# A change to a kernel

A Trainium2 kernel in raw Bass. Each change is traced through the code before it is run; then its result is given, and at the end why.

## The inputs

From the reference program:

~~~python
kernel_name = 'mk_hybrid_d1_jaxref_r8_28cec6'
~~~

The reference program's inputs, by name, type and shape:

~~~text
L0_attn_a_x: float32 [4, 512, 256]
L0_attn_a_w_y: float32 [256, 256]
L0_attn_a_b_y: float32 [256]
L0_attn_a_w_x: float32 [256, 256]
L0_attn_a_b_x: float32 [256]
L0_attn_a_conv_w: float32 [4, 256]
L0_attn_a_conv_b: float32 [256]
L0_attn_a_a_param: float32 [256]
L0_attn_a_w_ig: float32 [256, 256]
L0_attn_a_b_ig: float32 [256]
L0_attn_a_w_ag: float32 [256, 256]
L0_attn_a_b_ag: float32 [256]
L0_attn_a_w_out: float32 [256, 256]
L0_attn_a_b_out: float32 [256]
L0_attn_b_wq: float32 [256, 256]
L0_attn_b_wk: float32 [256, 256]
L0_attn_b_wv: float32 [256, 256]
L0_attn_b_tau: float32 [1]
L0_attn_b_nu: float32 [1]
L0_ffn_gate_w: float32 [16, 256]
L0_ffn_w1: float32 [16, 256, 176]
L0_ffn_w2: float32 [16, 176, 256]
L0_ffn_sw1: float32 [1, 256, 176]
L0_ffn_sw2: float32 [1, 176, 256]
~~~

## The kernel

This version passes the check below. Parts that the changes do not touch are left out, as marked.

~~~python
from contextlib import ExitStack
import concourse.bass as bass
import numpy as np
from concourse import mybir
ALU = mybir.AluOpType
ACT = mybir.ActivationFunctionType
F32 = mybir.dt.float32
F32R = mybir.dt.float32r
BF16 = mybir.dt.bfloat16
U32 = mybir.dt.uint32
AX_X = mybir.AxisListType.X
P = 128
B, T, D = 4, 512, 256
KD = D // P
TT = T // P
L = 256
TAPS = 4
E, H, TOPK = 16, 176, 2
G = 4
GS = E // G
NCH = -(-(E + 1) * H // P)
NROUTED = E * H // P
HID = NCH * P
assert E * H == NROUTED * P
HEADS, HD = 16, 16
HH = HEADS // 2
HP = HH // 2
HW = HH * HD
PAIR = 2
LN_EPS = 1e-5
L2_EPS = 1e-8
TOP_EPS = 1e-20
NEG = -1.0e30
NVEC = 10
(V_BY, V_BX, V_CB, V_AP, V_BIG, V_BAG, V_CW) = range(7)
MATS_A = 5
M_Y, M_X, M_IG, M_AG, M_OUT = range(MATS_A)
class Count:
    def __init__(self):
        self.n = {}
    def next(self, name, by=1):
        self.n[name] = self.n.get(name, 0) + by
        return self.n[name]
    def before(self, name):
        n = self.n.get(name, 0)
        self.n[name] = n + 1
        return n
def weave(main, n_main, side, n_side):
    done = 0
    for i in range(n_main):
        next(main)
        while done * n_main < (i + 1) * n_side:
            next(side)
            done += 1
    for rest in (main, side):
        assert next(rest, "end") == "end"
def run_all(steps):
    for _ in steps:
        pass
def hybrid_kernel(nc, x, mats_a, w_qkv, gate_w, w1, w2, vecs, b_out, tau, nu, sel, out):
    ctx = ExitStack()
    with ctx:
        def sb(name, shape, dt=F32, on=ctx):
            return on.enter_context(nc.sbuf_tensor(name, shape, dt))
        sems = []
        def sem(name):
            s = ctx.enter_context(nc.semaphore(name))
            sems.append(s)
            return s
        banks = [ctx.enter_context(nc.psum_tensor(f"bank{i}", [P, 512], F32)) for i in range(8)]
# ... lines 71 to 87 left out
        phalf = sb("phalf", [P, 3 * HH])
        taub = sb("taub", [P, 1])
# ... lines 90 to 92 left out
        def clear_all():
            for s in sems:
                nc.sync.sem_clear(s)
            nc.all_engine_barrier()
        QA = B
# ... lines 98 to 100 left out
            def sba(name, shape, dt=F32):
                return sb(name, shape, dt, a_ctx)
# ... lines 103 to 109 left out
            def v(which, m):
                return vec[:, 2 * which + m:2 * which + m + 1]
# ... lines 112 to 120 left out
                    def _(sp):
                        sp.dma_start(vec[:, :], vecs).then_inc(p_v, 16)
                        for kk in range(KD):
                            sp.dma_start(stage_a[:, kk, :], mats_a[kk * P:(kk + 1) * P, :]).then_inc(p_wa, 16)
                        for kk in range(KD):
                            sp.dma_start(stage_q[:, kk, :], w_qkv[kk * P:(kk + 1) * P, :]).then_inc(p_q, 16)
                        for kk in range(KD):
                            sp.dma_start(stage_g[:, kk, :], gate_w[kk * P:(kk + 1) * P, :]).then_inc(p_g, 16)
                        sp.dma_start(boutb[:, :], b_out.rearrange("(o d) -> o d", o=1).broadcast_to([P, D])).then_inc(p_b, 16)
                        sp.dma_start(taub[:, :], tau.rearrange("(o d) -> o d", o=1).broadcast_to([P, 1])).then_inc(p_b, 16)
                        sp.dma_start(nub[:, :], nu.rearrange("(o d) -> o d", o=1).broadcast_to([P, 1])).then_inc(p_b, 16)
                        sp.wait_ge(p_b, 48)
# ... lines 133 to 152 left out
                    def _(act):
                        act.wait_ge(p_v, 16)
                        act.activation(sp1[:, :], vec[:, 2 * V_AP:2 * V_AP + 2], ACT.Abs).then_inc(p_act, 1)
                        act.wait_ge(p_act, 1)
                        act.activation(sp2[:, :], sp1[:, :], ACT.Exp, scale=-1.0).then_inc(p_act, 1)
                        act.wait_ge(p_act, 2)
                        act.wait_ge(p_id, 5)
                        act.activation(sp1[:, :], sp2[:, :], ACT.Ln, bias=one[:, :]).then_inc(p_act, 1)
                        act.wait_ge(p_q, 16 * KD)
                        act.activation(wqkv[0][:, :, :], stage_q[:, :, :], ACT.Copy).then_inc(p_hi, 1)
                        act.wait_ge(p_g, 16 * KD)
                        act.activation(gw[0][:, :, :], stage_g[:, :, :], ACT.Copy).then_inc(p_hi, 1)
                    @block.vector
                    def _(dve):
                        for kk in range(KD):
                            dve.wait_ge(p_wa, 16 * KD)
                            dve.tensor_copy(wa[0][:, kk, :], stage_a[:, kk, :]).then_inc(p_self, 1)
                            dve.wait_ge(p_self, 2 * kk + 1)
                            dve.tensor_tensor(wa[1][:, kk, :], stage_a[:, kk, :], wa[0][:, kk, :].bitcast(F32),
                                              ALU.subtract).then_inc(p_self, 1)
                        dve.wait_ge(p_act, 3)
                        dve.scalar_tensor_tensor(out=nsp[:, :], in0=vec[:, 2 * V_AP:2 * V_AP + 2], scalar=0.0,
                                                 in1=sp1[:, :], op0=ALU.max, op1=ALU.add).then_inc(p_self, 1)
                        dve.wait_ge(p_self, 2 * KD + 1)
                        dve.tensor_scalar(nsp[:, :], nsp[:, :], -8.0, None, ALU.mult).then_inc(p_self, 1)
# ... lines 178 to 200 left out
                    def _(sp):
                        sp.dma_start(xs[:, :, :], x_rows[bass.ds(it, 1), :, :, :].rearrange("o p t d -> (o p) t d")).then_inc(a_x, 16)
                        for kk in range(KD):
                            sp.dma_start(st1[:, kk, :], w1[kk * P:(kk + 1) * P, bass.ds(it * W1Q, W1Q)]).then_inc(a_w1, 16)
                        sp.dma_start(st2[:, :, :], w2.rearrange("(q c p) d -> q p c d", p=P, q=QA)[bass.ds(it, 1), :, :, :]
                                     .rearrange("o p c d -> (o p) c d")).then_inc(a_w2, 16)
                        sp.wait_ge(a_xsum, TT)
                        sp.dma_start(out_rows[bass.ds(it, 1), :, :, :].rearrange("o p t d -> (o p) t d"), xs[:, :, :]).then_inc(a_out, 16)
                        sp.wait_ge(a_out, 16)
# ... lines 210 to 258 left out
                        def link(ins):
                            ins.then_inc(a_self, 1)
                            dve.wait_ge(a_self, n.next("self"))
# ... lines 262 to 314 left out
                        def product(bank, mat, m, hi, lo):
                            for kk in range(KD):
                                w = [wa[i][:, kk, mat * L + m * P:mat * L + (m + 1) * P] for i in range(2)]
                                pe.matmul(bank, w[0], hi[:, kk, :], start=(kk == 0), stop=False)
                                pe.matmul(bank, w[1], hi[:, kk, :], start=False, stop=False)
                                last = pe.matmul(bank, w[0], lo[:, kk, :], start=False, stop=(kk == KD - 1))
                            return last
# ... lines 322 to 342 left out
        Z, CWB, ACC, SC, TP, OV = banks[0], banks[1], banks[2:4], banks[4:6], banks[6], banks[7]
        xs = sb("xs", [P, PAIR, TT, D])
        big = sb("big", [P, TT * D])
        xn = big[:, :].rearrange("p (t d) -> p t d", t=TT)
        yT = big[:, :].rearrange("p (m t) -> p m t", m=KD)
        th = sb("th", [P, 2, T])
        tv = sb("tv", [P, 2, T])
        tvh = sb("tvh", [P, 2, T], F32R)
        tvl = sb("tvl", [P, 2, T], F32R)
        cT = [sb(f"cT{b}", [P, T], F32R) for b in range(PAIR)]
        score = sb("score", [P, TT, G, GS])
        pmx = sb("pmx", [P, TT, G, 2])
        pmn = sb("pmn", [P, TT, G, 2])
        gsum = sb("gsum", [P, TT, G])
        gbest = sb("gbest", [P, TT, G])
        gcmp = sb("gcmp", [P, TT, G, G])
        gcm2 = sb("gcm2", [P, TT, G, G])
        tri = sb("tri", [P, G, G])
        iot = sb("iot", [P, E])
        top8 = sb("top8", [P, TT, 8])
        idx8 = sb("idx8", [P, TT, 8], U32)
        idxf = sb("idxf", [P, TT, TOPK])
        wsum = sb("wsum", [P, TT])
        wtop = sb("wtop", [P, TT, TOPK])
        cw = sb("cw", [P, TT, E])
        cw2 = sb("cw2", [P, TT, E])
        cc = sb("cc", [P, TT, P], F32R)
        sq = sb("sq", [P, 2, 3 * HW])
        nrm = sb("nrm", [P, 3 * HH])
        nrt = sb("nrt", [P, 3 * HH])
        qkn = sb("qkn", [P, 2 * HW])
        stq = sb("stq", [P, HH, 4, HD], F32R)
        stk = sb("stk", [P, HH, 4, HD], F32R)
        qT = sb("qT", [P, HP, T], F32R)
        kT = sb("kT", [P, HP, T], F32R)
        vt = sb("vt", [P, TT, HW])
        pr = sb("pr", [P, 2, T])
        prT = sb("prT", [P, 2, T])
        nmax = sb("nmax", [P, 2])
        den = sb("den", [P, 2, HH])
        rden = sb("rden", [P, HH])
        ov = sb("ov", [P, HW])
        UNITS = [(qt, h) for qt in range(TT) for h in range(HH)]
        NU = len(UNITS)
        N_EXPERTS = 3 * (NCH + 1)
        N_LN, N_ROUTE, N_FIN = 6, 8, 4
        N_HALF = TT + 2 + NU + 4
        X_EXPERTS, X_ATTENTION = 2, 2 * TT
        def evacuates(u):
            return "dve" if u % 3 == 2 else "act"
        (x_in, x_out, c_sel, c_pool, self_dve, self_pool, ln_stats, rstd_ok, xn_ok, xt_ps, xt_hi, xt_lo, rt_ps,
         rt_exp, comb_ok, ct_ps, ct_ok, z_full, tanh_ok, z_used, c_full, t_ok, th_ok, tl_ok, o_done, acc_out,
         fin_ps, x_upd, qkv_ps, sq_ok, nrm_ok, nrt_ok, qkv_used, qk_ok, sh_ok, st_ok, stT_ps, qkT_ok, sc_ps,
         max_ok, p_ok, pT_ps, pT_ok, pv_ps, ov_free) = (
            sem(name) for name in (
                "x_in", "x_out", "c_sel", "c_pool", "self_dve", "self_pool", "ln_stats", "rstd_ok", "xn_ok",
                "xt_ps", "xt_hi", "xt_lo", "rt_ps", "rt_exp", "comb_ok", "ct_ps", "ct_ok", "z_full", "tanh_ok",
                "z_used", "c_full", "t_ok", "th_ok", "tl_ok", "o_done", "acc_out", "fin_ps", "x_upd", "qkv_ps",
                "sq_ok", "nrm_ok", "nrt_ok", "qkv_used", "qk_ok", "sh_ok", "st_ok", "stT_ps", "qkT_ok", "sc_ps",
                "max_ok", "p_ok", "pT_ps", "pT_ok", "pv_ps", "ov_free"))
        SELC = NROUTED * P // 4
        assert SELC <= TT * D
        with nc.Block() as block:
            @block.gpsimd
            def _(pool):
                pool.memset(tri[:, :, :], 1.0).then_inc(c_pool, 1)
                pool.memset(cc[:, :, :].bitcast(F32), 0.0).then_inc(c_pool, 1)
                pool.iota(iot[:, :], pattern=[[1, E]], base=0, channel_multiplier=0,
                          allow_small_or_imprecise_dtypes=True).then_inc(c_pool, 1)
                pool.wait_ge(c_pool, 3)
                pool.affine_select(out=tri[:, :, :], in_=tri[:, :, :], compare_op=ALU.is_gt, fill=0.0,
                                   base=0, pattern=[[1, G], [-1, G]], channel_multiplier=0).then_inc(c_pool, 1)
            @block.sync
            def _(sp):
                for j in range(4):
                    sp.wait_ge(c_sel, j + 1)
                    sp.dma_start(big[0:2 * E, 0:SELC], sel[:, j * SELC:(j + 1) * SELC]).then_inc(x_in, 16)
            @block.vector
            def _(dve):
                dve.memset(big[:, :], 0.0).then_inc(c_sel, 1)
                for j in range(4):
                    dve.wait_ge(x_in, 16 * (j + 1))
                    dve.tensor_copy(selr[:, j * SELC:(j + 1) * SELC], big[:, 0:SELC]).then_inc(c_sel, 1)
        clear_all()
        def round_of_two(norm, route, experts, finish, half):
            def attention(b):
                yield from finish(b)
                yield from norm(b)
                yield from half(b, 0)
                yield from half(b, 1)
                yield from norm(b)
                yield from route(b)
            def norm_route(b):
                yield from norm(b)
                yield from route(b)
            n_attention = N_FIN + 2 * N_LN + 2 * N_HALF + N_ROUTE
            for _ in norm_route(0):
                pass
            weave(experts(0), N_EXPERTS, norm_route(1), N_LN + N_ROUTE)
            weave(experts(1), N_EXPERTS, attention(0), n_attention)
            weave(experts(0), N_EXPERTS, attention(1), n_attention)
            weave(experts(1), N_EXPERTS, finish(0), N_FIN)
            for _ in finish(1):
                pass
        with nc.Fori(0, B // PAIR) as it:
            with nc.Block() as block:
                @block.sync
                def _(sp):
                    for b in range(PAIR):
                        sp.dma_start(xs[:, b, :, :], out_rows[bass.ds(it * PAIR + b, 1), :, :, :]
                                     .rearrange("o p t d -> (o p) t d")).then_inc(x_in, 16)
                    for b in range(PAIR):
                        sp.wait_ge(x_upd, PAIR * (X_EXPERTS + X_ATTENTION) + (b + 1) * X_EXPERTS)
                        sp.dma_start(out_rows[bass.ds(it * PAIR + b, 1), :, :, :].rearrange("o p t d -> (o p) t d"),
                                     xs[:, b, :, :]).then_inc(x_out, 16)
                    sp.wait_ge(x_out, 16 * PAIR)
                @block.tensor
                def _(pe):
                    n = Count()
                    def split_product(o, a, b, start, stop):
                        pe.matmul(o, a[0], b[0], start=start, stop=False)
                        pe.matmul(o, a[1], b[0], start=False, stop=False)
                        return pe.matmul(o, a[0], b[1], start=False, stop=stop)
                    def norm(b):
                        for _ in range(3):
                            yield
                        pe.wait_ge(xn_ok, n.next("xn", TT))
                        for kk in range(KD):
                            for t in range(TT):
                                last = pe.transpose(SC[kk][:, t * P:(t + 1) * P], xn[:, t, kk * P:(kk + 1) * P], ident[:, :])
                            last.then_inc(xt_ps, 1)
                            yield
                        pe.wait_ge(xt_lo, n.next("xt_lo", KD))
                        yield
# ... lines 477 to 491 left out
                    def experts(b):
                        pe.wait_ge(ct_ok, n.next("ct"))
                        inst = n.before("experts")
                        for c in range(NCH + 1):
                            g = inst * NCH + c
                            if c < NCH:
                                hid = slice(c * P, (c + 1) * P)
                                if g:
                                    pe.wait_ge(z_used, g)
                                for kk in range(KD):
                                    last = split_product(Z[:, :], (w1h[:, kk, hid], w1l[:, kk, hid]),
                                                         (xTh[b][:, kk, :], xTl[b][:, kk, :]), kk == 0, kk == KD - 1)
                                last.then_inc(z_full, 1)
                            if c < NROUTED:
                                if g:
                                    pe.wait_ge(t_ok, g)
                                pe.matmul(CWB[:, :], selr[:, c * P:(c + 1) * P], cT[b][:, :], start=True, stop=True).then_inc(c_full, 1)
                            yield
                            if c >= 1:
                                if c == 1 and inst:
                                    pe.wait_ge(acc_out, KD * inst)
                                pe.wait_ge(th_ok, g)
                                pe.wait_ge(tl_ok, g)
                            for m in range(KD):
                                if c >= 1:
                                    k = (g - 1) % 2
                                    last = split_product(ACC[m][:, :], (w2h[:, c - 1, m * P:(m + 1) * P], w2l[:, c - 1, m * P:(m + 1) * P]),
                                                         (tvh[:, k, :], tvl[:, k, :]), c == 1, c == NCH)
                                    if m == KD - 1:
                                        last.then_inc(o_done, 1)
                                yield
                    def finish(b):
                        yield
                        pe.wait_ge(acc_out, n.next("acc", KD))
                        for j in range(2):
                            for t in range(2):
                                for kk in range(KD):
                                    last = pe.transpose(SC[j][:, t * D + kk * P:t * D + (kk + 1) * P],
                                                        yT[:, kk, (2 * j + t) * P:(2 * j + t + 1) * P], ident[:, :])
                            last.then_inc(fin_ps, 1)
                            yield
                        yield
                    def half(b, hf):
                        cols = slice(hf * 3 * HW, (hf + 1) * 3 * HW)
                        for t in range(TT + 2):
                            if t < TT:
                                if t >= 2:
                                    pe.wait_ge(qkv_used, n.n.get("qkv_used", 0) + t - 1)
                                tok = slice(t * P, (t + 1) * P)
                                for kk in range(KD):
                                    last = split_product(SC[t % 2][:, 0:3 * HW], (xTh[b][:, kk, tok], xTl[b][:, kk, tok]),
                                                         (wqkv[0][:, kk, cols], wqkv[1][:, kk, cols]), kk == 0, kk == KD - 1)
                                last.then_inc(qkv_ps, 1)
                            if t >= 2:
                                pe.wait_ge(st_ok, n.next("st", 2))
                                k = n.n.get("qkT", 0) + 2 * (t - 2)
                                if k:
                                    pe.wait_ge(qkT_ok, k)
                                for bank, st in ((TP, stq), (OV, stk)):
                                    rows = st[:, :, :, :].bitcast(F32).rearrange("p (j h) f d -> p j (h f d)", h=2)
                                    if bank is OV and t == 2 and n.n.get("ov", 0):
                                        pe.wait_ge(ov_free, n.n["ov"])
                                    for j in range(HP):
                                        last = pe.transpose(bank[:, j * P:(j + 1) * P], rows[:, j, :], ident[:, :])
                                    last.then_inc(stT_ps, 1)
                            yield
                        n.next("qkv_used", TT)
                        pe.wait_ge(qkT_ok, n.next("qkT", 2 * TT))
                        for u in range(NU + 4):
                            if 3 <= u < NU + 3:
                                qt, h = UNITS[u - 3]
                                pe.wait_ge(pT_ok, n.next("pT"))
                                if h == 0 and n.before("ov"):
                                    pe.wait_ge(ov_free, n.n["ov"] - 1)
                                for j in range(qt + 1):
                                    last = pe.matmul(OV[:, h * HD:(h + 1) * HD], prT[:, (u - 3) % 2, j * P:(j + 1) * P],
                                                     vt[:, j, h * HD:(h + 1) * HD], start=(j == 0), stop=(j == qt))
                                last.then_inc(pv_ps, 1)
                            if 2 <= u < NU + 2:
                                qt, h = UNITS[u - 2]
                                pe.wait_ge(p_ok, n.next("p"))
                                for j in range(qt + 1):
                                    last = pe.transpose(TP[:, j * P:(j + 1) * P], pr[:, u % 2, j * P:(j + 1) * P], ident[:, :])
                                last.then_inc(pT_ps, 1)
                            if u < NU:
                                qt, h = UNITS[u]
                                w = (qt + 1) * P
                                r = slice((h % 2) * 64, (h % 2) * 64 + 64)
                                pe.matmul(SC[u % 2][:, 0:w], qT[r, h // 2, qt * P:(qt + 1) * P], kT[r, h // 2, 0:w],
                                          start=True, stop=False)
                                pe.matmul(SC[u % 2][:, w - P:w], identb[:, :], maskb[:, :], start=False, stop=True).then_inc(sc_ps, 1)
                            yield
                    round_of_two(norm, route, experts, finish, half)
                @block.scalar
                def _(act):
                    n = Count()
                    def norm(b):
                        for _ in range(3):
                            yield
                        for kk in range(KD):
                            act.wait_ge(xt_ps, n.next("xt"))
                            act.activation(xTh[b][:, kk, :], SC[kk][:, :], ACT.Copy).then_inc(xt_hi, 1)
                            yield
                        yield
                    def route(b):
                        act.wait_ge(rt_ps, n.next("rt"))
                        act.activation(score[:, :, :, :].rearrange("p t g e -> p (t g e)"), TP[:, 0:TT * E], ACT.Exp,
                                       scale=-1.0).then_inc(rt_exp, 1)
                        for _ in range(N_ROUTE - 2):
                            yield
                        act.wait_ge(ct_ps, n.next("ct"))
                        act.activation(cT[b][:, :], TP[:, :], ACT.Copy).then_inc(ct_ok, 1)
                        yield
                        yield
                    def experts(b):
                        for c in range(NCH + 1):
                            if c < NCH:
                                g = n.before("z")
                                act.wait_ge(z_full, g + 1)
                                if g >= 2:
                                    act.wait_ge(t_ok, g - 1)
                                act.activation(th[:, g % 2, :], Z[:, :], ACT.Tanh, scale=0.5).then_inc(tanh_ok, 1)
                            yield
                            yield
                            yield
                    def finish(b):
                        act.wait_ge(o_done, n.next("fin", NCH))
                        act.activation(yT[:, 0, :], ACC[0][:, :], ACT.Copy).then_inc(acc_out, 1)
                        for _ in range(N_FIN):
                            yield
                    def half(b, hf):
                        for t in range(TT + 2):
                            if t < TT:
                                act.wait_ge(qkv_ps, n.next("qkv"))
                                act.activation(sq[:, t % 2, :], SC[t % 2][:, 0:3 * HW], ACT.Square).then_inc(sq_ok, 1)
                            if t >= 2:
                                for bank, dst in ((TP, qT), (OV, kT)):
                                    act.wait_ge(stT_ps, n.next("stT"))
                                    act.activation(dst[:, :, (t - 2) * P:(t - 1) * P],
                                                   bank[:, :].rearrange("p (j q) -> p j q", j=HP), ACT.Copy).then_inc(qkT_ok, 1)
                            yield
                        for u in range(NU + 4):
                            if u < NU:
                                qt, h = UNITS[u]
                                w = (qt + 1) * P
                                act.wait_ge(max_ok, n.next("max"))
                                act.activation(pr[:, u % 2, 0:w], SC[u % 2][:, 0:w], ACT.Exp, bias=nmax[:, u % 2:u % 2 + 1],
                                               accum_out=den[:, qt % 2, h:h + 1]).then_inc(p_ok, 1)
                            if 2 <= u < NU + 2:
                                qt, h = UNITS[u - 2]
                                k = n.next("pT")
                                if evacuates(u - 2) == "act":
                                    act.wait_ge(pT_ps, k)
                                    act.activation(prT[:, u % 2, 0:(qt + 1) * P], TP[:, 0:(qt + 1) * P], ACT.Copy).then_inc(pT_ok, 1)
                            yield
                    round_of_two(norm, route, experts, finish, half)
                @block.gpsimd
                def _(pool):
                    n = Count()
                    def norm(b):
                        pool.wait_ge(ln_stats, n.next("ln", TT))
                        pool.tensor_scalar(vare[:, :], mv[:, :, 1], LN_EPS, None, ALU.add).then_inc(self_pool, 1)
                        pool.wait_ge(self_pool, n.next("self"))
                        pool.tensor_tensor(rstd[:, :], vare[:, :], mhalf[:, :], ALU.pow).then_inc(rstd_ok, 1)
                        for _ in range(N_LN):
                            yield
                    def route(b):
                        for _ in range(N_ROUTE):
                            yield
                    def experts(b):
                        for c in range(NCH + 1):
                            if c < NCH:
                                g = n.before("t")
                                pool.wait_ge(t_ok, g + 1)
                                if g >= 2:
                                    pool.wait_ge(o_done, g - 1)
                                pool.tensor_copy(tvh[:, g % 2, :], tv[:, g % 2, :]).then_inc(th_ok, 1)
                                pool.wait_ge(th_ok, g + 1)
                                pool.tensor_tensor(tvl[:, g % 2, :], tv[:, g % 2, :], tvh[:, g % 2, :].bitcast(F32),
                                                   ALU.subtract).then_inc(tl_ok, 1)
                            yield
                            yield
                            yield
                    def finish(b):
                        for _ in range(N_FIN):
                            yield
                    def half(b, hf):
                        for t in range(TT + 2):
                            if t < TT:
                                pool.wait_ge(nrm_ok, n.next("nrm"))
                                pool.tensor_tensor(nrt[:, :], nrm[:, :], phalf[:, :], ALU.pow).then_inc(nrt_ok, 1)
                            yield
                        for u in range(NU + 4):
                            yield
                    round_of_two(norm, route, experts, finish, half)
                @block.vector
                def _(dve):
                    n = Count()
                    def link(ins):
                        ins.then_inc(self_dve, 1)
                        dve.wait_ge(self_dve, n.next("self"))
                    def norm(b):
                        if n.n.get("upd", 0):
                            dve.wait_ge(x_upd, n.n["upd"])
                        else:
                            dve.wait_ge(x_in, 16 * PAIR)
# ... lines 698 to 702 left out
                        for t in range(TT):
                            dve.tensor_scalar(xn[:, t, :], xs[:, b, t, :], mv[:, t, 0:1], rstd[:, t:t + 1],
                                              ALU.subtract, ALU.mult).then_inc(xn_ok, 1)
                        yield
                        yield
# ... lines 708 to 713 left out
                    def route(b):
# ... lines 715 to 761 left out
                        link(dve.tensor_copy(cc[:, :, 0:E], cw[:, :, :]))
                        dve.tensor_tensor(cc[:, :, E:2 * E], cw[:, :, :], cc[:, :, 0:E].bitcast(F32), ALU.subtract).then_inc(comb_ok, 1)
                        for _ in range(N_ROUTE - 4):
                            yield
                    def experts(b):
                        for c in range(NCH + 1):
                            if c < NCH:
                                g = n.before("z")
                                k = g % 2
                                dve.wait_ge(tanh_ok, g + 1)
                                dve.scalar_tensor_tensor(out=th[:, k, :], in0=th[:, k, :], scalar=1.0, in1=Z[:, :],
                                                         op0=ALU.add, op1=ALU.mult).then_inc(z_used, 1)
                                dve.wait_ge(z_used, g + 1)
                                if g >= 2:
                                    dve.wait_ge(tl_ok, g - 1)
                                if c < NROUTED:
                                    dve.wait_ge(c_full, n.next("c"))
                                    dve.tensor_tensor(tv[:, k, :], th[:, k, :], CWB[:, :], ALU.mult).then_inc(t_ok, 1)
                                else:
                                    dve.tensor_scalar(tv[:, k, :], th[:, k, :], 0.5, None, ALU.mult).then_inc(t_ok, 1)
                            yield
                            yield
                            yield
                    def finish(b):
                        dve.wait_ge(o_done, n.next("fin", NCH))
                        dve.tensor_copy(yT[:, 1, :], ACC[1][:, :]).then_inc(acc_out, 1)
                        yield
                        for j in range(2):
                            dve.wait_ge(fin_ps, n.next("fin_ps"))
                            rows = xs[:, b, 2 * j:2 * j + 2, :].rearrange("p t d -> p (t d)")
                            dve.tensor_tensor(rows, SC[j][:, :], rows, ALU.add).then_inc(x_upd, 1)
                            n.next("upd")
                            yield
                        yield
                    def half(b, hf):
                        for t in range(TT + 2):
                            if t < TT:
                                dve.wait_ge(sq_ok, n.next("sq"))
                                dve.tensor_reduce(nrm[:, :], sq[:, t % 2, :].rearrange("p (h d) -> p h d", d=HD),
                                                  AX_X, ALU.add).then_inc(nrm_ok, 1)
                                dve.wait_ge(nrt_ok, n.next("nrt"))
                                link(dve.tensor_scalar(nrt[:, :], nrt[:, :], L2_EPS, None, ALU.add))
                                link(dve.reciprocal(nrt[:, :], nrt[:, :]))
                                link(dve.tensor_scalar(nrt[:, 0:HH], nrt[:, 0:HH], taub[:, 0:1], None, ALU.mult))
                                src = SC[t % 2][:, 0:3 * HW].rearrange("p (h d) -> p h d", d=HD)
                                inv = nrt[:, :].unsqueeze(2).broadcast_to([P, 3 * HH, HD])
                                link(dve.tensor_tensor(qkn[:, :].rearrange("p (h d) -> p h d", d=HD),
                                                       src[:, 0:2 * HH, :], inv[:, 0:2 * HH, :], ALU.mult))
                                dve.tensor_tensor(vt[:, t, :].rearrange("p (h d) -> p h d", d=HD),
                                                  src[:, 2 * HH:, :], inv[:, 2 * HH:, :], ALU.mult).then_inc(qkv_used, 1)
                                k = n.n.get("stT", 0) + 2 * t
                                if k:
                                    dve.wait_ge(stT_ps, k)
                                for st, first, step, c in ((stq, (0, 1), 2, 0), (stk, (0, 2), 1, HW)):
                                    rows = qkn[:, c:c + HW].rearrange("p (h d) -> p h d", d=HD)
                                    both = rows.unsqueeze(2).broadcast_to([P, HH, 2, HD])
                                    hi = st[:, :, first[0]:first[0] + step + 1:step, :]
                                    lo = st[:, :, first[1]:first[1] + step + 1:step, :]
                                    link(dve.tensor_copy(hi, both))
                                    dve.tensor_tensor(lo, both, hi.bitcast(F32), ALU.subtract).then_inc(st_ok, 1)
                            yield
                        n.next("stT", 2 * TT)
                        for u in range(NU + 4):
                            if u < NU:
                                qt, h = UNITS[u]
                                dve.wait_ge(sc_ps, n.next("sc"))
                                dve.tensor_reduce(nmax[:, u % 2:u % 2 + 1], SC[u % 2][:, 0:(qt + 1) * P], AX_X, ALU.max,
                                                  negate=True).then_inc(max_ok, 1)
                            if 2 <= u < NU + 2:
                                qt, h = UNITS[u - 2]
                                k = n.next("pT")
                                if evacuates(u - 2) == "dve":
                                    dve.wait_ge(pT_ps, k)
                                    dve.tensor_copy(prT[:, u % 2, 0:(qt + 1) * P], TP[:, 0:(qt + 1) * P]).then_inc(pT_ok, 1)
                            if u >= 3:
                                k = n.n.get("pv", 0) + u - 2
                                if u < NU + 3 and UNITS[u - 3][1] == HH - 1:
                                    qt = UNITS[u - 3][0]
                                    dve.wait_ge(pv_ps, k)
                                    link(dve.reciprocal(rden[:, :], den[:, qt % 2, :]))
                                    link(dve.tensor_scalar(rden[:, :], rden[:, :], nub[:, 0:1], None, ALU.mult))
                                    dve.tensor_tensor(ov[:, :].rearrange("p (h d) -> p h d", d=HD),
                                                      OV[:, 0:HW].rearrange("p (h d) -> p h d", d=HD),
                                                      rden[:, :].unsqueeze(2).broadcast_to([P, HH, HD]), ALU.mult).then_inc(ov_free, 1)
                                    dve.wait_ge(ov_free, n.next("ov"))
                                    rows = xs[:, b, qt, hf * HW:(hf + 1) * HW]
                                    dve.tensor_tensor(rows, rows, ov[:, :], ALU.add).then_inc(x_upd, 1)
                                    n.next("upd")
                            yield
                        n.next("pv", NU)
                    round_of_two(norm, route, experts, finish, half)
            clear_all()
def kernel(**inputs):
# ... lines 855 to 867 left out
    rows = [a[pre + k] for k in ("b_y", "b_x", "conv_b", "a_param", "b_ig", "b_ag")] + list(a[pre + "conv_w"])
    vecs = np.stack(rows).reshape(NVEC, 2, P).transpose(2, 0, 1).reshape(P, NVEC * 2)
    sel = np.tile(np.repeat(np.eye(E, dtype=np.float32), H, axis=1), (2, 1))
# ... lines 871 to 876 left out
    args = [nc.dram_tensor(k, v.shape, mybir.dt.from_np(v.dtype), kind="ExternalInput").ap() for k, v in arrays.items()]
    out = nc.dram_tensor("out", (B, T, D), F32, kind="ExternalOutput").ap()
# ... lines 879 to 882 left out
~~~

## The check

Each version is built for the chip and then run in the instruction-level simulator with its race detector on. The run must end, and the outputs must be finite and agree with the reference within bounds. A version can fail by a data race, a semaphore race, a deadlock, NaN or inf, wrong values, a read of memory that it has not written, or a refusal by the build. The simulator fills memory that was never written with NaN and refuses most reads of bytes that still belong to an earlier tile.

## Change 1, to the kernel above

~~~diff
--- before.py
+++ after.py
@@ -8,6 +8,7 @@
 F32R = mybir.dt.float32r
 BF16 = mybir.dt.bfloat16
 U32 = mybir.dt.uint32
+I32 = mybir.dt.int32
 AX_X = mybir.AxisListType.X
 P = 128
 B, T, D = 4, 512, 256
@@ -345,18 +346,19 @@
         big = sb("big", [P, TT * D])
         xn = big[:, :].rearrange("p (t d) -> p t d", t=TT)
         yT = big[:, :].rearrange("p (m t) -> p m t", m=KD)
+        spare = big[:, TT * D // 2:]
+        pmx, pmn = (spare[:, i * TT * G * 2:(i + 1) * TT * G * 2].rearrange("p (t g e) -> p t g e", t=TT, g=G) for i in range(2))
+        gcmp, gcm2 = (spare[:, (i + 1) * TT * G * G:(i + 2) * TT * G * G].rearrange("p (t g e) -> p t g e", t=TT, g=G) for i in range(2))
+        cw, cw2 = (spare[:, (i + 3) * TT * E:(i + 4) * TT * E].rearrange("p (t e) -> p t e", t=TT) for i in range(2))
+        ov = big[:, 0:HW]
         th = sb("th", [P, 2, T])
         tv = sb("tv", [P, 2, T])
         tvh = sb("tvh", [P, 2, T], F32R)
         tvl = sb("tvl", [P, 2, T], F32R)
         cT = [sb(f"cT{b}", [P, T], F32R) for b in range(PAIR)]
         score = sb("score", [P, TT, G, GS])
-        pmx = sb("pmx", [P, TT, G, 2])
-        pmn = sb("pmn", [P, TT, G, 2])
         gsum = sb("gsum", [P, TT, G])
         gbest = sb("gbest", [P, TT, G])
-        gcmp = sb("gcmp", [P, TT, G, G])
-        gcm2 = sb("gcm2", [P, TT, G, G])
         tri = sb("tri", [P, G, G])
         iot = sb("iot", [P, E])
         top8 = sb("top8", [P, TT, 8])
@@ -364,41 +366,40 @@
         idxf = sb("idxf", [P, TT, TOPK])
         wsum = sb("wsum", [P, TT])
         wtop = sb("wtop", [P, TT, TOPK])
-        cw = sb("cw", [P, TT, E])
-        cw2 = sb("cw2", [P, TT, E])
         cc = sb("cc", [P, TT, P], F32R)
-        sq = sb("sq", [P, 2, 3 * HW])
-        nrm = sb("nrm", [P, 3 * HH])
-        nrt = sb("nrt", [P, 3 * HH])
-        qkn = sb("qkn", [P, 2 * HW])
+        raw = sb("raw", [P, TT, 3 * HW])
+        nrm = sb("nrm", [P, TT, 3 * HH])
+        nrt = sb("nrt", [P, TT, 3 * HH])
+        nry = sb("nry", [P, TT, 3 * HH])
+        vt = raw[:, :, 2 * HW:]
         stq = sb("stq", [P, HH, 4, HD], F32R)
         stk = sb("stk", [P, HH, 4, HD], F32R)
         qT = sb("qT", [P, HP, T], F32R)
         kT = sb("kT", [P, HP, T], F32R)
-        vt = sb("vt", [P, TT, HW])
         pr = sb("pr", [P, 2, T])
+        sq = pr[:, :, 0:3 * HW]
         prT = sb("prT", [P, 2, T])
         nmax = sb("nmax", [P, 2])
         den = sb("den", [P, 2, HH])
         rden = sb("rden", [P, HH])
-        ov = sb("ov", [P, HW])
         UNITS = [(qt, h) for qt in range(TT) for h in range(HH)]
         NU = len(UNITS)
         N_EXPERTS = 3 * (NCH + 1)
         N_LN, N_ROUTE, N_FIN = 6, 8, 4
-        N_HALF = TT + 2 + NU + 4
+        N_PREP = 2 * TT + 5
+        N_HALF = N_PREP + NU + 4
         X_EXPERTS, X_ATTENTION = 2, 2 * TT
         def evacuates(u):
             return "dve" if u % 3 == 2 else "act"
         (x_in, x_out, c_sel, c_pool, self_dve, self_pool, ln_stats, rstd_ok, xn_ok, xt_ps, xt_hi, xt_lo, rt_ps,
          rt_exp, comb_ok, ct_ps, ct_ok, z_full, tanh_ok, z_used, c_full, t_ok, th_ok, tl_ok, o_done, acc_out,
-         fin_ps, x_upd, qkv_ps, sq_ok, nrm_ok, nrt_ok, qkv_used, qk_ok, sh_ok, st_ok, stT_ps, qkT_ok, sc_ps,
+         fin_ps, x_upd, qkv_ps, sq_ok, raw_ok, st_ok, stT_ps, qkT_ok, sc_ps,
          max_ok, p_ok, pT_ps, pT_ok, pv_ps, ov_free) = (
             sem(name) for name in (
                 "x_in", "x_out", "c_sel", "c_pool", "self_dve", "self_pool", "ln_stats", "rstd_ok", "xn_ok",
                 "xt_ps", "xt_hi", "xt_lo", "rt_ps", "rt_exp", "comb_ok", "ct_ps", "ct_ok", "z_full", "tanh_ok",
                 "z_used", "c_full", "t_ok", "th_ok", "tl_ok", "o_done", "acc_out", "fin_ps", "x_upd", "qkv_ps",
-                "sq_ok", "nrm_ok", "nrt_ok", "qkv_used", "qk_ok", "sh_ok", "st_ok", "stT_ps", "qkT_ok", "sc_ps",
+                "sq_ok", "raw_ok", "st_ok", "stT_ps", "qkT_ok", "sc_ps",
                 "max_ok", "p_ok", "pT_ps", "pT_ok", "pv_ps", "ov_free"))
         SELC = NROUTED * P // 4
         assert SELC <= TT * D
@@ -533,29 +534,32 @@
                         yield
                     def half(b, hf):
                         cols = slice(hf * 3 * HW, (hf + 1) * 3 * HW)
-                        for t in range(TT + 2):
-                            if t < TT:
+                        for i in range(N_PREP):
+                            if i < TT:
+                                t = i
                                 if t >= 2:
-                                    pe.wait_ge(qkv_used, n.n.get("qkv_used", 0) + t - 1)
+                                    pe.wait_ge(raw_ok, n.n.get("raw", 0) + t - 1)
                                 tok = slice(t * P, (t + 1) * P)
                                 for kk in range(KD):
                                     last = split_product(SC[t % 2][:, 0:3 * HW], (xTh[b][:, kk, tok], xTl[b][:, kk, tok]),
                                                          (wqkv[0][:, kk, cols], wqkv[1][:, kk, cols]), kk == 0, kk == KD - 1)
                                 last.then_inc(qkv_ps, 1)
-                            if t >= 2:
+                            if i == TT:
+                                n.next("raw", TT)
+                            if i >= TT + 5:
+                                t = i - TT - 5
                                 pe.wait_ge(st_ok, n.next("st", 2))
-                                k = n.n.get("qkT", 0) + 2 * (t - 2)
+                                k = n.n.get("qkT", 0) + 2 * t
                                 if k:
                                     pe.wait_ge(qkT_ok, k)
                                 for bank, st in ((TP, stq), (OV, stk)):
                                     rows = st[:, :, :, :].bitcast(F32).rearrange("p (j h) f d -> p j (h f d)", h=2)
-                                    if bank is OV and t == 2 and n.n.get("ov", 0):
+                                    if bank is OV and t == 0 and n.n.get("ov", 0):
                                         pe.wait_ge(ov_free, n.n["ov"])
                                     for j in range(HP):
                                         last = pe.transpose(bank[:, j * P:(j + 1) * P], rows[:, j, :], ident[:, :])
                                     last.then_inc(stT_ps, 1)
                             yield
-                        n.next("qkv_used", TT)
                         pe.wait_ge(qkT_ok, n.next("qkT", 2 * TT))
                         for u in range(NU + 4):
                             if 3 <= u < NU + 3:
@@ -612,6 +616,11 @@
                                     act.wait_ge(t_ok, g - 1)
                                 act.activation(th[:, g % 2, :], Z[:, :], ACT.Tanh, scale=0.5).then_inc(tanh_ok, 1)
                             yield
+                            if c < NCH:
+                                act.wait_ge(t_ok, g + 1)
+                                if g >= 2:
+                                    act.wait_ge(o_done, g - 1)
+                                act.activation(tvh[:, g % 2, :], tv[:, g % 2, :], ACT.Copy).then_inc(th_ok, 1)
                             yield
                             yield
                     def finish(b):
@@ -620,14 +629,16 @@
                         for _ in range(N_FIN):
                             yield
                     def half(b, hf):
-                        for t in range(TT + 2):
-                            if t < TT:
+                        for i in range(N_PREP):
+                            if i < TT:
                                 act.wait_ge(qkv_ps, n.next("qkv"))
-                                act.activation(sq[:, t % 2, :], SC[t % 2][:, 0:3 * HW], ACT.Square).then_inc(sq_ok, 1)
-                            if t >= 2:
+                                act.activation(sq[:, i % 2, :], SC[i % 2][:, 0:3 * HW], ACT.Square).then_inc(sq_ok, 1)
+                                act.activation(raw[:, i, :], SC[i % 2][:, 0:3 * HW], ACT.Copy).then_inc(raw_ok, 1)
+                            if i >= TT + 5:
+                                t = i - TT - 5
                                 for bank, dst in ((TP, qT), (OV, kT)):
                                     act.wait_ge(stT_ps, n.next("stT"))
-                                    act.activation(dst[:, :, (t - 2) * P:(t - 1) * P],
+                                    act.activation(dst[:, :, t * P:(t + 1) * P],
                                                    bank[:, :].rearrange("p (j q) -> p j q", j=HP), ACT.Copy).then_inc(qkT_ok, 1)
                             yield
                         for u in range(NU + 4):
@@ -659,29 +670,13 @@
                         for _ in range(N_ROUTE):
                             yield
                     def experts(b):
-                        for c in range(NCH + 1):
-                            if c < NCH:
-                                g = n.before("t")
-                                pool.wait_ge(t_ok, g + 1)
-                                if g >= 2:
-                                    pool.wait_ge(o_done, g - 1)
-                                pool.tensor_copy(tvh[:, g % 2, :], tv[:, g % 2, :]).then_inc(th_ok, 1)
-                                pool.wait_ge(th_ok, g + 1)
-                                pool.tensor_tensor(tvl[:, g % 2, :], tv[:, g % 2, :], tvh[:, g % 2, :].bitcast(F32),
-                                                   ALU.subtract).then_inc(tl_ok, 1)
-                            yield
-                            yield
+                        for _ in range(N_EXPERTS):
                             yield
                     def finish(b):
                         for _ in range(N_FIN):
                             yield
                     def half(b, hf):
-                        for t in range(TT + 2):
-                            if t < TT:
-                                pool.wait_ge(nrm_ok, n.next("nrm"))
-                                pool.tensor_tensor(nrt[:, :], nrm[:, :], phalf[:, :], ALU.pow).then_inc(nrt_ok, 1)
-                            yield
-                        for u in range(NU + 4):
+                        for _ in range(N_HALF):
                             yield
                     round_of_two(norm, route, experts, finish, half)
                 @block.vector
@@ -772,8 +767,6 @@
                                 dve.scalar_tensor_tensor(out=th[:, k, :], in0=th[:, k, :], scalar=1.0, in1=Z[:, :],
                                                          op0=ALU.add, op1=ALU.mult).then_inc(z_used, 1)
                                 dve.wait_ge(z_used, g + 1)
-                                if g >= 2:
-                                    dve.wait_ge(tl_ok, g - 1)
                                 if c < NROUTED:
                                     dve.wait_ge(c_full, n.next("c"))
                                     dve.tensor_tensor(tv[:, k, :], th[:, k, :], CWB[:, :], ALU.mult).then_inc(t_ok, 1)
@@ -781,6 +774,10 @@
                                     dve.tensor_scalar(tv[:, k, :], th[:, k, :], 0.5, None, ALU.mult).then_inc(t_ok, 1)
                             yield
                             yield
+                            if c < NCH:
+                                dve.wait_ge(th_ok, g + 1)
+                                dve.tensor_tensor(tvl[:, k, :], tv[:, k, :], tvh[:, k, :].bitcast(F32),
+                                                  ALU.subtract).then_inc(tl_ok, 1)
                             yield
                     def finish(b):
                         dve.wait_ge(o_done, n.next("fin", NCH))
@@ -794,31 +791,44 @@
                             yield
                         yield
                     def half(b, hf):
-                        for t in range(TT + 2):
-                            if t < TT:
+                        def heads(ap):
+                            return ap.rearrange("p (h d) -> p h d", d=HD)
+                        def stack(t):
+                            dve.wait_ge(raw_ok, n.n["raw"])
+                            link(dve.tensor_tensor(heads(raw[:, t, :]), heads(raw[:, t, :]),
+                                                   nrt[:, t, :].unsqueeze(2).broadcast_to([P, 3 * HH, HD]), ALU.mult))
+                            k = n.n.get("stT", 0) + 2 * t
+                            if k:
+                                dve.wait_ge(stT_ps, k)
+                            for st, first, step, c in ((stq, (0, 1), 2, 0), (stk, (0, 2), 1, HW)):
+                                both = heads(raw[:, t, c:c + HW]).unsqueeze(2).broadcast_to([P, HH, 2, HD])
+                                hi = st[:, :, first[0]:first[0] + step + 1:step, :]
+                                lo = st[:, :, first[1]:first[1] + step + 1:step, :]
+                                link(dve.tensor_copy(hi, both))
+                                dve.tensor_tensor(lo, both, hi.bitcast(F32), ALU.subtract).then_inc(st_ok, 1)
+                        n.next("raw", TT)
+                        for i in range(N_PREP):
+                            if i < TT:
                                 dve.wait_ge(sq_ok, n.next("sq"))
-                                dve.tensor_reduce(nrm[:, :], sq[:, t % 2, :].rearrange("p (h d) -> p h d", d=HD),
-                                                  AX_X, ALU.add).then_inc(nrm_ok, 1)
-                                dve.wait_ge(nrt_ok, n.next("nrt"))
-                                link(dve.tensor_scalar(nrt[:, :], nrt[:, :], L2_EPS, None, ALU.add))
-                                link(dve.reciprocal(nrt[:, :], nrt[:, :]))
-                                link(dve.tensor_scalar(nrt[:, 0:HH], nrt[:, 0:HH], taub[:, 0:1], None, ALU.mult))
-                                src = SC[t % 2][:, 0:3 * HW].rearrange("p (h d) -> p h d", d=HD)
-                                inv = nrt[:, :].unsqueeze(2).broadcast_to([P, 3 * HH, HD])
-                                link(dve.tensor_tensor(qkn[:, :].rearrange("p (h d) -> p h d", d=HD),
-                                                       src[:, 0:2 * HH, :], inv[:, 0:2 * HH, :], ALU.mult))
-                                dve.tensor_tensor(vt[:, t, :].rearrange("p (h d) -> p h d", d=HD),
-                                                  src[:, 2 * HH:, :], inv[:, 2 * HH:, :], ALU.mult).then_inc(qkv_used, 1)
-                                k = n.n.get("stT", 0) + 2 * t
-                                if k:
-                                    dve.wait_ge(stT_ps, k)
-                                for st, first, step, c in ((stq, (0, 1), 2, 0), (stk, (0, 2), 1, HW)):
-                                    rows = qkn[:, c:c + HW].rearrange("p (h d) -> p h d", d=HD)
-                                    both = rows.unsqueeze(2).broadcast_to([P, HH, 2, HD])
-                                    hi = st[:, :, first[0]:first[0] + step + 1:step, :]
-                                    lo = st[:, :, first[1]:first[1] + step + 1:step, :]
-                                    link(dve.tensor_copy(hi, both))
-                                    dve.tensor_tensor(lo, both, hi.bitcast(F32), ALU.subtract).then_inc(st_ok, 1)
+                                link(dve.tensor_reduce(nrm[:, i, :], heads(sq[:, i % 2, :]), AX_X, ALU.add))
+                                if i == TT - 1:
+                                    link(dve.tensor_scalar(nry[:, :, :].bitcast(I32), nrm[:, :, :].bitcast(I32), 1, None,
+                                                           ALU.arith_shift_right))
+                                    link(dve.tensor_scalar(nry[:, :, :].bitcast(I32), nry[:, :, :].bitcast(I32), -1.0,
+                                                           float(0x5F3759DF), ALU.mult, ALU.add))
+                            elif i < TT + 4:
+                                if i < TT + 3:
+                                    link(dve.tensor_tensor(nrt[:, :, :], nry[:, :, :], nry[:, :, :], ALU.mult))
+                                    link(dve.tensor_tensor(nrt[:, :, :], nrt[:, :, :], nrm[:, :, :], ALU.mult))
+                                    link(dve.tensor_scalar(nrt[:, :, :], nrt[:, :, :], -0.5, 1.5, ALU.mult, ALU.add))
+                                    link(dve.tensor_tensor(nry[:, :, :], nry[:, :, :], nrt[:, :, :], ALU.mult))
+                                else:
+                                    link(dve.tensor_tensor(nrt[:, :, :], nry[:, :, :], nrm[:, :, :], ALU.mult))
+                                    link(dve.tensor_scalar(nrt[:, :, :], nrt[:, :, :], L2_EPS, None, ALU.add))
+                                    link(dve.reciprocal(nrt[:, :, :], nrt[:, :, :]))
+                                    link(dve.tensor_scalar(nrt[:, :, 0:HH], nrt[:, :, 0:HH], taub[:, 0:1], None, ALU.mult))
+                            if TT + 4 <= i < 2 * TT + 4:
+                                stack(i - TT - 4)
                             yield
                         n.next("stT", 2 * TT)
                         for u in range(NU + 4):
~~~

### Trace

1. Hunks in order.
- `I32` is added.
- `pmx, pmn, gcmp, gcm2, cw, cw2` become views of `spare`, the upper half of `big`; `ov = big[:, 0:HW]`.
- `sq` becomes `pr[:, :, 0:3 * HW]`; `raw` replaces `qkn` and supplies `vt`; `nrm/nrt/nry` hold all four tiles. `N_PREP` is added.
- Semaphores `nrm_ok, nrt_ok, qkv_used, qk_ok, sh_ok` go; `raw_ok` comes.
- PE `half`: the wait on `qkv_used` becomes one on `raw_ok`, and the transposes move to `i >= TT + 5`.
- ACT `experts` takes over `tvh`; ACT `half` writes `sq` and then `raw`.
- Pool loses `tvh`, `tvl` and the pow of `half`.
- DVE `experts` takes over `tvl` and drops its `tl_ok` wait. DVE `half` uses a bit-trick inverse square root, Newton steps and `stack`.

2. Views of `big`. `TT*D` = 1024, so `spare` is columns 512..1023. The pieces are pmx 0..31, pmn 32..63, gcmp 64..127, gcm2 128..191, cw 192..255 and cw2 256..319, with no overlap. They lie over `xn` tiles 2 and 3 and over `yT[:, 1, :]`. Most of DVE `route` is left out. What is printed shows `cw` being copied into `cc` by DVE, and DVE itself writes `yT[:, 1, :]`. PE has finished reading `xn` before `rt_ps`, by its in-order matmuls.

`ov` covers `yT[:, 0, 0:128]`, which ACT writes in `finish`. Between the last `ov` use and the next `finish` there is a `norm`, where DVE rewrites `xn`, PE waits `xn_ok`, and ACT waits `xt_ps`. That chain orders the two.

3. Expert split. For chunk g, DVE increments `t_ok` to g+1 in main step 3c. ACT waits `t_ok, g + 1` and `o_done, g - 1` in step 3c+1 and writes `tvh`. DVE waits `th_ok, g + 1` in step 3c+2 and writes `tvl`.

Could `tv[k]` be overwritten early, with the `tl_ok` wait gone? The writer of chunk g is DVE, which already waited `th_ok` ≥ g-1 at chunk g-2, and its own `tvl` read precedes it by that chunk's PE use. ACT's `o_done ≥ g-1` follows PE's `tl_ok` wait, so `tvh` is safe. For `tv`, the DVE read of chunk g-2 and the DVE write of chunk g sit on one queue with chunk g-1's `th_ok` wait between them; ACT issues that `tvh` only after `o_done ≥ g-2`. That `o_done` wait alone proves only chunk g-3's `tvl` complete. The read is however followed by DVE's own wait on `z_used`, g + 1, before chunk g's `tv` write; that increment sits on a DVE instruction issued after the read, so the wait shows the read complete.

Does the chain cycle? `o_done` g-1 comes from PE main step 3(g-1)+2, before ACT step 3g+1. No cycle.

4. `raw` and `SC`. PE at i=2 waits `raw_ok` ≥ 1, and ACT increments it with the Copy of tile 0, after the Square of tile 0 on the same queue. Both ACT reads of `SC[0]` come before the matmul overwrites it. DVE no longer reads `SC` here, so the banks are covered. `vt` of the previous half is read by PE before that PE's next `qkv_ps`; MATMULs complete in program order, so ACT's new `raw` write is ordered.

5. `sq` across halves. The last readers of `pr` in a half are PE transposes for units 30 and 31. 30%3=0 and 31%3=1, so ACT evacuates both and waits `pT_ps` for each. ACT's next `sq` write follows those. The new alias is safe at that end.

6. `sq` within a half. ACT writes `sq[:, i % 2, :]` at i=0,1,2,3, so slot 0 is written at i=0 and again at i=2. The reader is DVE: `dve.wait_ge(sq_ok, ...)`, then `link(dve.tensor_reduce(nrm[:, i, :], heads(sq[:, i % 2, :]), ...))`.

What makes ACT at i=2 wait for DVE's reduce at i=0? Before the change, PE's i=2 matmul waited `qkv_used`, which DVE raised after its reduce of that tile, so `qkv_ps` carried the order to ACT. Now ACT waits `qkv_ps` for tile 2, and PE waits `raw_ok` ≥ 1, raised by ACT itself. The ring is ACT → PE → ACT, and DVE is in none of it. The reduce's only increment is `self_dve`, awaited by DVE alone.

7. Could the woven expert steps supply that order by chance? NCH = ceil(2992/128) = 24, N_EXPERTS = 75. N_HALF = 13+36 = 49, n_attention = 4+12+98+8 = 122. Side step s runs after main step floor(s*75/122). In attention, `finish` is s=0..3, `norm` 4..9, and half 0 begins at s=10.
- i=0: s=10, after main 6. i=1: s=11, after main 6.
- i=2: s=12, after main 7. i=3: s=13, after main 7.

So between i=0 and i=2 the only main step on each engine is 7, that is c=2, second part. ACT there waits `t_ok` for chunk 2, which DVE raised in main 6, before the reduce of i=0, and `o_done`, which needs only earlier chunks. PE there waits `th_ok` and `tl_ok` for chunk 1; DVE issued that `tvl` in main 5. None of these follows the reduce. The ACT write at i=2 is unordered with the DVE read at i=0, and likewise i=3 with i=1.

8. Half 1: s=59,60,61,62 fall after main 36, 36, 37, 38. Main 37 on ACT waits `t_ok` of c=12, raised in DVE main 36 before those side steps. Main 38 brings ACT no wait. The same gap is open there.

9. Remaining places. `stack(t)` runs at i=8..11 and PE transposes at i=9..12, inside N_PREP=13. `st_ok` rises by 2 per tile as PE expects, and stack(t) waits `stT_ps` ≥ 2t, given by PE at i=8+t at the latest. No cycle. `raw_ok` gains 4 per half, and DVE's `n.next("raw", TT)` matches.

The seed through fp32 loses low bits of an integer near 1.6e9, about 64 units, which three Newton steps absorb. `nry` and `nrt` are written before they are read. The pow on Pool is replaced by DVE operations on SBUF, legal in memory. SBUF use changes by a few KiB per partition at most.

10. Weighing. Numerics, counts and the other aliases close. The two-slot `sq` reuse lost its only DVE-to-ACT edge when `qkv_used` was dropped, and the weave does not restore it in the first attention. The forecast is a data race in SBUF between ACT's Square at i=2 and DVE's reduce at i=0, met in the first `half`, ahead of any wrong value at the output.

Verdict before the run: it fails with a data race (chance of passing: 6 in 100).

### Result

The version failed with a data race.

~~~text
RaceCondition: Single-core race (core 0)
WRITE(pr) without proper synchronization with prior op READ(pr) which is DVE instruction #381, but this WRITE is only synchronized with DVE instructions through #380.
Prior Instruction I-5561 : DVE TensorReduce wait:S[sq_ok]>=1 out=[dt.float32@nrm_set:[[96, 128], [1, 24]]] in=[dt.float32@pr_set:[[1024, 128], [16, 24], [1, 16]]] op=AluOpType.add axis=AxisListType.X  update:S[self_dve]++1
Current Instruction I-4170 : ACT Activation wait:S[qkv_ps]>=3 out=[dt.float32@pr_set:[[1024, 128], [1, 384]]] in=[dt.float32@bank4_set:[[512, 128], [1, 384]], 0, 1, 0] func=ActivationFunctionType.Square  update:S[sq_ok]++1
~~~

## Trying a fix

Step 6 found it: I-4170 is ACT's Square at i=2 (qkv_ps>=3, bank4 being SC[0]), writing pr over DVE reduce I-5561 of i=0 (sq_ok>=1, #381; synchronized only through #380). The reduce needs a semaphore that ACT awaits before reusing its sq slot.

~~~diff
--- before.py
+++ after.py
@@ -394,5 +394,5 @@
         (x_in, x_out, c_sel, c_pool, self_dve, self_pool, ln_stats, rstd_ok, xn_ok, xt_ps, xt_hi, xt_lo, rt_ps,
          rt_exp, comb_ok, ct_ps, ct_ok, z_full, tanh_ok, z_used, c_full, t_ok, th_ok, tl_ok, o_done, acc_out,
-         fin_ps, x_upd, qkv_ps, sq_ok, raw_ok, st_ok, stT_ps, qkT_ok, sc_ps,
+         fin_ps, x_upd, qkv_ps, sq_ok, nrm_ok, raw_ok, st_ok, stT_ps, qkT_ok, sc_ps,
          max_ok, p_ok, pT_ps, pT_ok, pv_ps, ov_free) = (
             sem(name) for name in (
@@ -400,5 +400,5 @@
                 "xt_ps", "xt_hi", "xt_lo", "rt_ps", "rt_exp", "comb_ok", "ct_ps", "ct_ok", "z_full", "tanh_ok",
                 "z_used", "c_full", "t_ok", "th_ok", "tl_ok", "o_done", "acc_out", "fin_ps", "x_upd", "qkv_ps",
-                "sq_ok", "raw_ok", "st_ok", "stT_ps", "qkT_ok", "sc_ps",
+                "sq_ok", "nrm_ok", "raw_ok", "st_ok", "stT_ps", "qkT_ok", "sc_ps",
                 "max_ok", "p_ok", "pT_ps", "pT_ok", "pv_ps", "ov_free"))
         SELC = NROUTED * P // 4
@@ -633,4 +633,7 @@
                             if i < TT:
                                 act.wait_ge(qkv_ps, n.next("qkv"))
+                                k = n.before("nrm")
+                                if k >= 2:
+                                    act.wait_ge(nrm_ok, k - 1)
                                 act.activation(sq[:, i % 2, :], SC[i % 2][:, 0:3 * HW], ACT.Square).then_inc(sq_ok, 1)
                                 act.activation(raw[:, i, :], SC[i % 2][:, 0:3 * HW], ACT.Copy).then_inc(raw_ok, 1)
@@ -811,5 +814,6 @@
                             if i < TT:
                                 dve.wait_ge(sq_ok, n.next("sq"))
-                                link(dve.tensor_reduce(nrm[:, i, :], heads(sq[:, i % 2, :]), AX_X, ALU.add))
+                                dve.tensor_reduce(nrm[:, i, :], heads(sq[:, i % 2, :]), AX_X, ALU.add).then_inc(nrm_ok, 1)
+                                dve.wait_ge(nrm_ok, n.next("nrm"))
                                 if i == TT - 1:
                                     link(dve.tensor_scalar(nry[:, :, :].bitcast(I32), nrm[:, :, :].bitcast(I32), 1, None,
~~~

Before tile k is squared, ACT now waits for k-1 reduces, which include the one of tile k-2 in the same slot, in both halves. DVE awaits each nrm_ok increment itself, so nrm stays ordered for the seed and no increment runs ahead. The reduce two tiles back never depends on the waiting Square, so no cycle arises. The remaining risk is an earlier-hidden fault: the integer seed's values, or an alias of big in the left-out route lines. Chance of passing: 82 in 100.

The patched version passed the check.

The run confirms that with ACT's wait on `nrm_ok` the whole kernel passes; the patched version was not run on a chip. It cures the fault by adding the missing edge from reader to writer. It gives up only ACT's freedom to square a tile before DVE has reduced the one two tiles back. At i=0 and i=1 of later halves the wait adds nothing, since `max_ok` already orders those writes.

## Why change 1 failed

The Trainium skill's architecture overview gives the rule that decides the case: engines run in parallel and order only through semaphores. In the earlier passing kernel the slot reuse was protected by `pe.wait_ge(qkv_used, ...)`: DVE raised `qkv_used` after its reduce, so `qkv_ps` carried the order to ACT. A chip could therefore sum tile 2's squares into tile 0's norms (not run).

The trace in hindsight. Steps 6 and 7 decided it. Recounted, 24 chunks, 75 and 122 steps and main steps 6, 6, 7, 7 hold, as do 36, 36, 37, 38 in step 8. Step 2 rested partly on left-out `route` lines. The patched version keeps the `big` views, the dropped `tl_ok` wait, the `raw` scheme and the bit-trick seed, so the doubts of steps 2, 3, 4 and 9 are settled for the simulator. The message names only the i=2 pair in slot 0; that the i=3 and half-1 pairs of steps 7 and 8 raced too follows from the code, and no run showed it.

To carry over. When a change removes or replaces a semaphore wait, list every reuse of memory that the old wait ordered, also by way of a third engine, and check that each one still has a path of waits from its reader to its next writer. Here a wait that released a PSUM bank also ordered the reuse of an SBUF slot.
